# A change to a kernel

A Trainium2 kernel in raw Bass. Each change is traced through the code before it is run; then its result is given, and at the end why.

## The inputs

The reference program's inputs, by name, type and shape:

~~~text
L0_attn_x: float32 [4, 1024, 512]
L0_attn_Wq: float32 [512, 512]
L0_attn_Wk: float32 [512, 512]
L0_attn_Wv: float32 [512, 512]
L0_attn_Wo: float32 [512, 512]
L0_attn_rms_w: float32 [512]
L0_ffn_W_syn: float32 [2048, 512]
L0_ffn_b_syn: float32 [2048]
L0_ffn_W_out: float32 [512, 2048]
L0_ffn_b_out: float32 [512]
L0_ffn_gamma: float32 [512]
L0_ffn_beta: float32 [512]
~~~

## The kernel

This version passes the check below. Parts that the changes do not touch are left out, as marked.

~~~python
from contextlib import ExitStack
import concourse.bass as bass
from concourse import mybir
F32 = mybir.dt.float32
F16 = mybir.dt.float16
BF16 = mybir.dt.bfloat16
I32 = mybir.dt.int32
ALU = mybir.AluOpType
ACT = mybir.ActivationFunctionType
AX = mybir.AxisListType
P = 128
E = 512
H, DH = 16, 32
HG = H // 4
N = 2048
KB = E // P
NB = N // P
TOPK = max(1, int(N * (1.0 - 0.9)))
NT = 32
CHUNKS = 8
RING = 5
XS = 256.0
WS = 2.0 ** 14
AS = 256.0
QS = 32.0
# ... lines 26 to 34 left out
def build(nc, x, Wq, Wk, Wv, Wo, rms_w, W_syn, b_syn, W_out, b_out, gamma, beta,
          t_rot, t_dmask, t_qdec, t_kdec, t_rc, t_keep, t_ident, t_iota, out):
    ctx = ExitStack()
    with ctx:
        def sb(name, shape, dt):
            return ctx.enter_context(nc.sbuf_tensor(name, shape, dt))[:]
# ... lines 41 to 46 left out
        woutT = sb("woutT", [P, NB, E], F16)
        wo = sb("wo", [P, 2, KB, E], F16)
        rot = sb("rot", [P, CHUNKS, 3, 8], F32)
        dmask = sb("dmask", [P, H, P], F32)
        qdec = sb("qdec", [P, HG, P], F32)
        kdec = sb("kdec", [P, H], F32)
        rc = sb("rc", [P, CHUNKS, HG], F32)
        keep = sb("keep", [P, CHUNKS], F32)
        ident = sb("ident", [P, P], F32)
        ident16 = sb("ident16", [P, P], F16)
# ... lines 57 to 63 stand in the diff
        gam = sb("gam", [P, E], F32)
        bet = sb("bet", [P, E], F32)
# ... lines 66 to 69 left out
        hT = area1[:, 3 * N:4 * N].bitcast(F16).rearrange("p (b t) -> p b t", t=P)
        area2 = sb("area2", [P, 3 * KB * E], F32)
# ... lines 72 to 77 stand in the diff
        unused = Pr.rearrange("p r j c -> p (r j c)").bitcast(F16)
        pair_c = sb("pair_c", [P, 2 * E], F32)
# ... lines 80 to 83 left out
        xr, xn = xrn[:, :, 0, :], xrn[:, :, 1, :]
# ... lines 85 to 87 left out
        aT = pair_a[:, 0:E].rearrange("p (g c) -> p g c", g=HG)
        sq = pair_a[:, E:2 * E].rearrange("p (g c) -> p g c", g=HG)
        weighed = [Pr[:, 0], Pr[:, 1], aT, sq]
        state = sb("state", [P, P], F32)
# ... lines 92 to 98 stand in the diff
        st6 = sb("st6", [P, 2, 6], F32)
        seed6 = sb("seed6", [P, 4, 6], F32)
        c = sb("c", [P, 64], F32)
        names = {}
        def col(name, n=1):
            k = names.setdefault(name, sum(m for m in widths.values()))
            widths.setdefault(name, n)
            return c[:, k:k + n]
        widths = {}
        mv, ve, r256, nm = col("mv", 2), col("ve"), col("r256"), col("nm")
        mvD, veD, rD = col("mvD", 2), col("veD"), col("rD")
        mrD = col("mrD")
        veR, rstdR = col("veR"), col("rstdR")
        mhalf, half = col("mhalf"), col("half")
        xsum, xmean, xvar, eps_x = (col(k) for k in ("xsum", "xmean", "xvar", "eps_x"))
        ysum, ymean, yvar, eps_y = (col(k) for k in ("ysum", "ymean", "yvar", "eps_y"))
        none_left, crowded = col("none_left"), col("crowded")
        nt0, nt1, pre, nt2, t2 = (col(k) for k in ("nt0", "nt1", "pre", "nt2", "t2"))
        s1, s2, s3, rank, val, m8, fail, thr = (col(k) for k in ("s1", "s2", "s3", "rank", "val", "m8", "fail", "thr"))
        ndh, noff, vq = col("ndh"), col("noff"), col("vq")
        gs, so, ppp = col("gs"), col("so"), col("ppp")
# ... lines 120 to 126 stand in the diff
        rmsw = sb("rmsw", [P, KB], F32)
        syn_thr, out_thr = (pc[:, 21:22], pc[:, 22:23]), (pc[:, 46:47], pc[:, 47:48])
# ... lines 129 to 131 left out
        woutT32 = woutT.rearrange("p b n -> p (b n)").bitcast(F32)
        syn_in = [woutT32[:, 0:N], woutT32[:, N:2 * N], area1[:, 0:N], area1[:, N:2 * N]]
        out_in = [hl.rearrange("p a n -> p (a n)").bitcast(F32), area1[:, 3 * N:4 * N], syn_in[0], syn_in[1]]
        qkv_in = area2.rearrange("p (m b d) -> p m b d", m=3, b=KB)
# ... lines 136 to 141 left out
        rows4 = ctx.enter_context(nc.psum_tensor("rows4", [P, HG * 512], F32))[:]
        sbank = [rows4[:, i * 512:(i + 1) * 512] for i in range(HG)]
        p_av = sbank[3]
        p_ffn, p_wo = pb("p_ffn"), pb("p_wo")
# ... lines 146 to 149 left out
        half_ffn = [p_ffn[:, 0:E // 2], p_av[:, 0:E // 2]]
        h_flips = [proj[0], proj[1], sbank[1], sbank[2]]
        rowsums = {"syn": p_wo[:, 8:12], "out": p_wo[:, 16:20]}
        S = {k: sem(k) for k in (
            *(f"{w}_loaded{q}" for w in ("syn", "out") for q in range(4)), *(f"qkv_loaded{m}" for m in range(3)),
            "synT0", "synT2", "syn_flip", "syn_flat1", "syn_flat3", "x_flip", *(f"outT{q}" for q in range(4)),
            "ident_loaded", "ident16_ready", "rot_loaded", "b_loaded", "bb_loaded", "rows_loaded", "tables_loaded", "dmask_loaded", "wo_loaded", "constants",
            "qkv_abs", "row_ready", "row_top", "row_all", "qkv_scale", "qkv_whi0", "qkv_whi1", "qkv_whi2", "qkv_wlo",
            "bsyn_max", "bout_ready", "syn_abs", "syn_absv", "syn_sum", "syn_thr", "syn_sign", "syn_tern",
            "out_abs", "out_sum", "out_mean", "out_thr", "out_sign", *(f"out_tern{q}" for q in range(4)), "gb_scale", "gb_ready", "wo_scaled", "wo_abs", "wo_factor", "wo_high", "wo_low", "spread", "spread_root",
# ... lines 160 to 166 stand in the diff
            "ffn_done", "y_ready", "yst", "rD_ready", "yn_ready", "yg_ready", "out_ready", "out_stored", "seed", "passed")}
        block = ctx.enter_context(nc.Block())
# ... lines 169 to 173 left out
        def wait(eng, name, tile, per, n):
            value = tile.n * per + n
            if value <= 0:
                return
            eng.wait_ge(S[name], value)
        def apart(eng):
            eng.sem_inc(S["passed"], 1)
        def slot(ring, t):
            return ring[:, t.n % RING, :]
# ... lines 183 to 191 left out
        T28, T29, T30, T31 = Tile(NT // 2 - 2, 0), Tile(NT // 2 - 2, 1), Tile(NT // 2 - 1, 0), Tile(NT // 2 - 1, 1)
# ... lines 193 to 316 left out
        def _(act):
# ... lines 318 to 336 left out
            def qkv_high(m):
                act.wait_ge(S["qkv_scale"], m + 1)
                nc.scalar.activation(wqkv[:, 0, :, m * E:(m + 1) * E], qkv_in[:, m], ACT.Copy,
                                     scale=pc[:, 36 + m:37 + m]).then_inc(S[f"qkv_whi{m}"], 1)
# ... lines 341 to 362 left out
            def out_mean():
# ... lines 364 to 366 left out
            def qkv_out(b, m):
# ... lines 368 to 372 left out
                nc.scalar.activation(dst, proj[(b.par + m) % 2], ACT.Copy,
                                     scale=QS / (WS * XS)).then_inc(S["qkv_out"], 1)
# ... lines 375 to 383 left out
            def row_shift(a):
                wait(act, "r256_ready", a, 1, 1)
                nc.scalar.activation(nm, xmean, ACT.Copy, scale=r256).then_inc(S["nm_ready"], 1)
            def out_stats(d):
                wait(act, "y_ready", d, 1, 1)
                nc.scalar.activation(ymean, ysum, ACT.Copy, scale=-1.0 / E).then_inc(S["yst"], 1)
                wait(act, "yst", d, 4, 1)
                nc.scalar.activation(dump_y, net(d), ACT.Square, bias=ymean, accum_out=yvar).then_inc(S["yst"], 1)
                wait(act, "yst", d, 4, 2)
                nc.scalar.activation(veD, yvar, ACT.Identity, scale=1.0 / E, bias=eps_y).then_inc(S["yst"], 1)
            def out_shift(d):
                wait(act, "rD_ready", d, 1, 1)
                nc.scalar.activation(mrD, ymean, ACT.Copy, scale=rD).then_inc(S["yst"], 1)
            def state_scaled(t):
# ... lines 398 to 401 left out
                for g in range(HG):
                    head = slice(g * DH, (g + 1) * DH)
                    nc.scalar.activation(kvs[:, head], state[:, head], ACT.Copy,
                                         scale=rc[:, t.n % CHUNKS, g:g + 1]).then_inc(S["kvs_ready"], 1)
# ... lines 406 to 408 left out
            def guess_moved(t):
                wait(act, "sum1", t, 1, 1)
                wait(act, "nt_step", t, 5, 1)
                nc.scalar.activation(nt1, s1, ACT.Identity, scale=ndh, bias=pre).then_inc(S["nt_step"], 1)
            def guess_settled(t):
# ... lines 414 to 417 left out
                nc.scalar.activation(nt2, s2, ACT.Identity, scale=ndh, bias=pre).then_inc(S["nt_step"], 1)
                wait(act, "nt_step", t, 5, 4)
                nc.scalar.activation(t2, nt2, ACT.Copy, scale=-1.0).then_inc(S["nt_step"], 1)
            def normalised(a):
                wait(act, "nm_ready", a, 1, 1)
                wait(act, "y_ready", a, 1, -RING + 1)
# ... lines 424 to 432 left out
            def qk_high(b):
                for m in range(2):
                    wait(act, "rot_step", b, 4, 4)
                    wait(act, "kST" if m else "qST", b, 16, 0)
                    nc.scalar.activation(qks[:, m, 0], qk[:, b.par, m * E:(m + 1) * E], ACT.Copy).then_inc(S["qk_hi"], 1)
            def syn_flat(q):
                for g in range(4):
                    act.wait_ge(S["syn_flip"], 2 * q - 2 + g + 1)
                    nc.scalar.activation(wsynT[:, 4 * q + g].rearrange("p k t -> p (k t)"), flips[q][g],
                                         ACT.Copy).then_inc(S["syn_flat3"], 1)
            def prologue():
                first, second = Tile(0, 0), Tile(0, 1)
                act.dma_start(ident, t_ident).then_inc(S["ident_loaded"], 16)
# ... lines 446 to 471 left out
                syn_flat(3)
# ... lines 473 to 481 stand in the diff
                wait(act, "av_done", t, 1, 0)
# ... lines 483 to 486 left out
            def third_count(t):
                wait(act, "nt_step", t, 5, 5)
                if t.n == NT - 1:
# ... lines 490 to 494 left out
            def hidden_high(u, src):
                wait(act, "h_ready", u, 1, 1)
# ... lines 497 to 499 left out
                nc.scalar.activation(hl[:, 0, :], src, ACT.Copy).then_inc(S["hi_ready"], 1)
            def out_normalised(d):
                wait(act, "yst", d, 4, 4)
                nc.scalar.activation(net(d), net(d), ACT.Identity, scale=rD, bias=mrD).then_inc(S["yn_ready"], 1)
            def attention_out(t):
                wait(act, "av_done", t, 1, 1)
                wait(act, "al_ready", t, 1, 0)
                nc.scalar.activation(aT, heads_out, ACT.Copy).then_inc(S["aT_ready"], 1)
                wait(act, "ss_done", t, 1, 0)
                nc.scalar.activation(sq, heads_out, ACT.Square).then_inc(S["sq_ready"], 1)
# ... lines 510 to 532 left out
            def second_step():
# ... lines 534 to 548 left out
                sign("out", out_in[1], signs_b, out_thr[1])
                act.wait_ge(S["outT0"], 16)
# ... lines 551 to 556 stand in the diff
                if t.n == 0:
                    first_step()
# ... lines 559 to 576 left out
                qkv_out(b, 2)
                state_scaled(t)
# ... lines 579 to 590 stand in the diff
                wait(act, "ffn_done", T31, 1, 0)
                nc.scalar.activation(hT[:, 4 * q:4 * q + 4, :].rearrange("p b t -> p (b t)"), h_flips[q],
                                     ACT.Copy).then_inc(S["hq_high"], 1)
            def last_steps():
# ... lines 595 to 597 left out
                diagonal(T30)
                second_count(T31)
                guess_settled(T31)
                attention_high(T30)
# ... lines 602 to 608 stand in the diff
                last_high(0)
                last_high(1)
                out_normalised(T29)
                out_stats(T30)
                last_high(2)
                last_high(3)
                out_shift(T30)
                out_normalised(T30)
# ... lines 617 to 620 left out
        def _(pool):
            nc.gpsimd.memset(mhalf, -0.5).then_inc(S["constants"], 1)
            nc.gpsimd.memset(half, 0.5).then_inc(S["constants"], 1)
            nc.gpsimd.memset(ones, 1.0).then_inc(S["constants"], 1)
            nc.gpsimd.memset(ones16, 1.0).then_inc(S["constants"], 1)
# ... lines 626 to 631 left out
            def low_half(a):
                wait(pool, "xn_ready", a, 1, 1)
                wait(pool, "xh_ready", a, 1, 1)
                nc.gpsimd.tensor_tensor(xhl[:, 1, :], slot(xn, a), xhl[:, 0, :], ALU.subtract).then_inc(S["xl_ready"], 1)
# ... lines 636 to 642 stand in the diff
                q4 = qk[:, b.par, :].rearrange("p (h a e) -> p h a e", a=2, e=16)
                r4 = rt.rearrange("p (h a e) -> p h a e", a=2, e=8)
                cos = trig[:, 0, :].unsqueeze(1).unsqueeze(1).to_broadcast([P, 2 * H, 2, 8])
                for a_ in range(2):
                    sn = trig[:, 1 + a_, :].unsqueeze(1).to_broadcast([P, 2 * H, 8])
# ... lines 648 to 651 left out
            def rotary_added(b):
# ... lines 653 to 655 left out
                nc.gpsimd.tensor_tensor(q4[:, :, :, 0:8], q4[:, :, :, 0:8], r4, ALU.add).then_inc(S["rot_step"], 1)
# ... lines 657 to 663 left out
            def q_joined(t):
                wait(pool, "qST", t, 16, 16)
                wait(pool, "inter_done", t, 1, -1)
                nc.gpsimd.tensor_tensor(qTd, qkT[:, 0, 0], qkT[:, 0, 1], ALU.add).then_inc(S["qT_joined"], 1)
            def prologue():
# ... lines 669 to 686 left out
                pool.wait_ge(S["spread"], 1)
                nc.gpsimd.tensor_tensor(pc[:, 55:56], pc[:, 52:53], half, ALU.pow).then_inc(S["spread_root"], 1)
            def root_of_squares(u):
                wait(pool, "veR_ready", u, 1, 1)
                nc.gpsimd.tensor_tensor(rstdR, veR, mhalf, ALU.pow).then_inc(S["rstdR_ready"], 1)
# ... lines 692 to 695 left out
            def attention_low(u):
                wait(pool, "ah_ready", u, 1, 1)
                wait(pool, "w_out", u, 1, 2 if u.n < NT - 1 else 1)
                nc.gpsimd.tensor_tensor(ahl[:, 1], aT, ahl[:, 0], ALU.subtract).then_inc(S["al_ready"], 1)
# ... lines 700 to 705 left out
            def squares_added(t):
                wait(pool, "sq_ready", t, 1, 1)
                nc.gpsimd.tensor_tensor(sq[:, 0:2, :], sq[:, 0:2, :], sq[:, 2:4, :], ALU.add).then_inc(S["sq_sum"], 1)
                wait(pool, "sq_sum", t, 2, 1)
                nc.gpsimd.tensor_tensor(sq[:, 0, :], sq[:, 0, :], sq[:, 1, :], ALU.add).then_inc(S["sq_sum"], 1)
# ... lines 711 to 713 left out
            def out_added(d):
                wait(pool, "yg_ready", d, 1, 1)
                wait(pool, "att_added", d, 1, 1)
                if d.n < NT - 3:
                    wait(pool, "out_stored", d, 16, 0)
                nc.gpsimd.tensor_tensor(final(d), net(d), slot(xr, d), ALU.add).then_inc(S["out_ready"], 1)
            def out_threshold():
                pool.wait_ge(S["out_mean"], 1)
                nc.gpsimd.tensor_scalar(out_thr[0], scale_out, 1e-8, 0.5, ALU.add, ALU.mult).then_inc(S["out_thr"], 1)
                pool.wait_ge(S["out_thr"], 1)
                nc.gpsimd.tensor_scalar(out_thr[1], out_thr[0], -1.0, 1.0, ALU.mult, ALU.mult).then_inc(S["out_thr"], 1)
            def step(pool, i, p):
# ... lines 726 to 731 left out
                wait(pool, "kv_done", t, 1, 0)
                if t.n == 0:
                    pool.wait_ge(S["tables_loaded"], 5 * 16)
                nc.gpsimd.tensor_tensor(vd.rearrange("p (h e) -> p h e", h=H),
# ... lines 736 to 744 stand in the diff
                    power(r256, ve, "r256_ready")
                if t.n == 0:
                    out_threshold()
# ... lines 748 to 755 stand in the diff
                    wait(pool, "ln_stat", a, 4, 4)
# ... lines 757 to 763 stand in the diff
                    squares_added(t)
# ... lines 765 to 768 left out
                if t.n == 0:
                    rotary(b)
                    rotary_added(b)
                    pool.wait_ge(S["bb_loaded"], 3 * 16)
                    nc.gpsimd.tensor_scalar(boutx, boutx, XS, 1.0, ALU.mult, ALU.mult).then_inc(S["bout_ready"], 1)
                    pool.wait_ge(S["bout_ready"], 1)
# ... lines 775 to 783 left out
            def last_steps():
                wait(pool, "h_ready", T30, 1, 1)
# ... lines 786 to 805 left out
        def _(pe):
            after = {(1, 0): ("qkv_out", 2), (1, 1): ("qkv_out", 3), (0, 3): ("qkv_out", 6), (0, 4): ("qkv_out", 5),
                     (1, 3): ("z_out", 4), (1, 4): ("z_out", 3)}
            def row_flipped(k):
# ... lines 810 to 815 left out
                nc.tensor.transpose(p_ffn[0:1, at:at + P], pc[:, c0:c0 + 1], ident).then_inc(S["row_ready"], 1)
            def row_spread(k):
                pe.wait_ge(S["row_top"], k + 1)
                spread = p_wo[:, k:k + 1] if k < 4 else p_ffn[:, 0:1]
                nc.tensor.matmul(spread, ones[0:1, :], tops[0:1, k:k + 1], start=True,
                                 stop=True).then_inc(S["row_all"], 1)
            def sums_spread(w):
# ... lines 823 to 828 left out
                nc.tensor.matmul(rowsums[w], ones, pc[:, c0:c0 + 4], start=True, stop=True).then_inc(S[f"{w}_sum"], 1)
            def syn_flipped(q):
                for g in range(4):
                    if q == 3:
                        pe.wait_ge(S["syn_flat1"], g + 1)
                    for k in range(KB):
                        at = slice(g * E + k * P, g * E + (k + 1) * P)
                        for n, signs in enumerate((syn_other[q], syn_t[q])):
                            pe.wait_ge(S["syn_sign"], q - 1 + n + 1)
                            last = nc.tensor.matmul(flips[q][g][:, k * P:(k + 1) * P], signs[:, at], ident16,
                                                    start=n == 0, stop=n == 1)
                    last.then_inc(S["syn_flip"], 1)
            def x_flipped(a):
                for l, name in enumerate(("xh_ready", "xl_ready")):
                    wait(pe, name, a, 1, 1)
                    for k in range(KB):
                        last = nc.tensor.matmul(x_flips[a.n][l][:, k * P:(k + 1) * P], xhl[:, l, k * P:(k + 1) * P],
                                                ident16, start=True, stop=True)
                    last.then_inc(S["x_flip"], 1)
            def projection(b, n, between=None):
# ... lines 849 to 858 left out
                if n < 3:
                    halves = ((0, 0), (1, 0), (0, 1)) if b.n == 0 else ((0, 0), (0, 1), (1, 0))
                    terms = [(k, l, w) for l, w in halves for k in range(KB)] if b.n == 0 else [
# ... lines 862 to 873 left out
                for m, (k, w) in enumerate(pairs):
# ... lines 875 to 878 left out
                    last = nc.tensor.matmul(bank, xT[:, b.par, k, :], w, start=m == 0, stop=m == len(pairs) - 1)
                last.then_inc(S["qkv_done" if n < 3 else "z_done"], 1)
# ... lines 881 to 914 left out
            def head_out(b, i):
                return sbank[i][rows32((i - b) % 4), 0:P]
            def scores(t):
                wait(pe, "qST", t, 16, 16)
                wait(pe, "kST", t, 16, 16)
# ... lines 920 to 925 stand in the diff
                            last = nc.tensor.matmul(sbank[i][:, b * P:(b + 1) * P], qkT[rows32(i), 1, l, b, :],
                                                    qkT[rows32(i), 0, m, b, :], start=l + m == 0, stop=l == 1)
                last.then_inc(S["scores_done"], 1)
            def values(t):
                wait(pe, "P_ready", t, 4, 4)
                for b in range(HG):
                    for i in range(HG):
                        h = 4 * b + i
                        last = nc.tensor.matmul(head_out(b, i), v[:, t.par, h * DH:(h + 1) * DH], weighed[i][:, b, :],
                                                start=t.n == 0, stop=True, skip_group_check=True)
                last.then_inc(S["av_done"], 1)
            def earlier_values(t):
# ... lines 938 to 940 left out
                for b in range(HG):
                    for i in range(HG):
                        last = nc.tensor.matmul(head_out(b, i), state[rows32(i), b * DH:(b + 1) * DH], qTd[rows32(i), b, :],
                                                start=True, stop=False, skip_group_check=True)
                last.then_inc(S["inter_done"], 1)
            def state_added(t):
                wait(pe, "vd_ready", t, 1, 1)
                wait(pe, "sq_ready", t, 1, 1)
                for h in range(H):
                    b, i = h // 4, h % 4
                    last = nc.tensor.matmul(sbank[2][rows32(i), b * DH:(b + 1) * DH],
                                            qk[:, t.par, E + h * DH:E + (h + 1) * DH],
                                            vd[:, h * DH:(h + 1) * DH], start=True, stop=True)
# ... lines 954 to 973 stand in the diff
                for q in (0, 2, 3):
                    pe.wait_ge(S[f"outT{q}"], 16)
                for k in range(2 * NB):
# ... lines 977 to 980 left out
                    if k == NB:
                        wait(pe, "loT", d, 16, 16)
                    for cols in (slice(0, P), slice(2 * P, E)):
                        nc.tensor.matmul(p_ffn[:, cols], hT[:, k, :], woutT[:, k % NB, cols],
                                         start=k == 0 and cols.start == 0, stop=False, skip_group_check=True)
                pe.wait_ge(S["outT1"], 16)
                for k in range(2 * NB):
                    last = nc.tensor.matmul(p_ffn[:, P:2 * P], hT[:, k, :], woutT[:, k % NB, P:2 * P],
                                            start=False, stop=k == 2 * NB - 1, skip_group_check=True)
                last.then_inc(S["ffn_done"], 1)
            def network_low(d, between=None):
                wait(pe, "loT", d, 16, 16)
# ... lines 993 to 1011 stand in the diff
                nc.tensor.matmul(sbank[0][:, 0:1], sq[:, 0, :], ones[:, 0:1], start=True, stop=True).then_inc(S["ss_done"], 1)
# ... lines 1013 to 1043 left out
            def last_failures():
                wait(pe, "fail_ready", T31, 1, 1)
# ... lines 1046 to 1052 stand in the diff
                wait(pe, "z_out", T31, 4, 4)
                wait(pe, "P_ready", T31, 4, 4)
                for k in range(4):
                    last = nc.tensor.transpose(h_flips[q][:, k * P:(k + 1) * P],
                                               z[:, 1, (4 * q + k) * P:(4 * q + k + 1) * P], ident)
                last.then_inc(S["hq_flip"], 1)
            def last_network(q, name):
                pe.wait_ge(S[name], q + 1)
                wait(pe, "y_ready", T31, 1, 0)
# ... lines 1062 to 1068 left out
            def last_halves():
                pe.wait_ge(S["hq_low"], 4)
                for l in range(2):
                    for at in (0, NB):
                        for k in range(NB - 4, NB):
                            last = network_half(at, k, l)
                    last.then_inc(S["ffn_done"], 1)
# ... lines 1076 to 1101 left out
        def _(dve):
            done = [0]
            def then(ins):
                done[0] += 1
                ins.then_inc(S["seed"], 1)
                dve.wait_ge(S["seed"], done[0])
# ... lines 1108 to 1118 left out
            def qkv_factor(m):
                dve.wait_ge(S["row_all"], m + 1)
                bound, pow_, scale = pc[:, 27 + m:28 + m], pc[:, 33 + m:34 + m], pc[:, 36 + m:37 + m]
# ... lines 1122 to 1124 left out
                nc.vector.tensor_scalar(scale, scale, WS, None, ALU.mult).then_inc(S["qkv_scale"], 1)
            def qkv_weights():
# ... lines 1127 to 1141 left out
                then(nc.vector.tensor_scalar(ppp, ppp, QS ** -3, None, ALU.mult))
# ... lines 1143 to 1147 left out
            def wo_factor():
                dve.wait_ge(S["row_all"], 5)
                then(nc.vector.tensor_scalar(pc[:, 59:60], p_ffn[:, 0:1], 1e-30, None, ALU.max))
# ... lines 1151 to 1156 stand in the diff
                dve.wait_ge(S["qkv_scale"], m + 1)
                nc.vector.scalar_tensor_tensor(wqkv[:, 1, :, m * E:(m + 1) * E], qkv_in[:, m], pc[:, 36 + m:37 + m],
                                               wqkv[:, 0, :, m * E:(m + 1) * E], ALU.mult,
                                               ALU.subtract).then_inc(S["qkv_wlo"], 1)
            def biases():
                dve.wait_ge(S["b_loaded"], 16)
                then(nc.vector.tensor_reduce(pc[:, 40:41], bs16, AX.X, ALU.max))
                then(nc.vector.tensor_reduce(pc[:, 42:43], bs16, AX.X, ALU.min))
                then(nc.vector.tensor_scalar(pc[:, 42:43], pc[:, 42:43], -1.0, None, ALU.mult))
                nc.vector.tensor_tensor(pc[:, 40:41], pc[:, 40:41], pc[:, 42:43], ALU.max).then_inc(S["bsyn_max"], 1)
# ... lines 1167 to 1190 left out
            def row_stats(a):
                dve.wait_ge(S[f"x_loaded{a.par}"], a.half * 16 + 16)
                nc.vector.bn_stats(st6[:, 0, :], slot(xr, a)).then_inc(S["ln_stat"], 1)
# ... lines 1194 to 1196 left out
                nc.vector.tensor_scalar(ve, mv[:, 1:2], LN_EPS, 1.0 / (XS * XS), ALU.add, ALU.mult).then_inc(S["ln_stat"], 2)
# ... lines 1198 to 1200 left out
            def z_chunk(b, n):
# ... lines 1202 to 1204 left out
                nc.vector.scalar_tensor_tensor(z[:, b.par, n * 512:(n + 1) * 512], proj[(b.par + 3 + turn(b, n)) % 2], gs,
                                               gb[:, n * 512:(n + 1) * 512], ALU.mult, ALU.add).then_inc(S["z_out"], 1)
# ... lines 1207 to 1209 left out
            def prologue():
# ... lines 1211 to 1213 left out
                nc.vector.tensor_copy(ident16, ident).then_inc(S["ident16_ready"], 1)
# ... lines 1215 to 1233 left out
                nc.vector.tensor_scalar(pc[:, 52:53], pc[:, 51:52], 1e-30, None, ALU.max).then_inc(S["spread"], 1)
# ... lines 1235 to 1238 left out
                nc.vector.scalar_tensor_tensor(nt0, pc[:, 55:56], -1.2816, pc[:, 56:57], ALU.mult,
                                               ALU.add).then_inc(S["guess_ready"], 1)
                wo_factor()
            def wo_high():
                dve.wait_ge(S["wo_factor"], 1)
                nc.vector.tensor_scalar(wo[:, 0], wo_in, pc[:, 58:59], None, ALU.mult).then_inc(S["wo_high"], 1)
            def wo_low():
                dve.wait_ge(S["wo_high"], 1)
                dve.wait_ge(S["wo_factor"], 1)
                nc.vector.scalar_tensor_tensor(wo[:, 1], wo_in, pc[:, 58:59], wo[:, 0], ALU.mult,
                                               ALU.subtract).then_inc(S["wo_low"], 1)
            def ternary_of_signs(q, n):
                dve.wait_ge(S["out_sign"], n)
                if q < 3:
                    nc.vector.tensor_tensor(out_t[q], out_t[q], signs_b, ALU.add).then_inc(S[f"out_tern{q}"], 1)
                else:
                    for l in range(2):
                        part = out_t[q][:, l * N // 2:(l + 1) * N // 2]
                        nc.vector.tensor_tensor(part, part, halves_3[l], ALU.add).then_inc(S["out_tern3"], 1)
            def probs(t, i):
                wait(dve, "scores_done", t, 1, 1)
                if i < 2:
                    wait(dve, *(("sum2", t, 1, 1) if t.n == NT - 1 else ("sum3", t, 1, 1)))
                else:
                    wait(dve, "al_ready", t, 1, 0)
                    wait(dve, "ss_done", t, 1, 0)
                nc.vector.scalar_tensor_tensor(weighed[i], sbank[i].rearrange("p (b c) -> p b c", b=HG), ppp, dmask4[:, i],
# ... lines 1266 to 1288 stand in the diff
                wait(dve, "top_step", t, 12, 0)
                for n in range(4 * k, 4 * k + 4):
                    nc.vector.max(cand[:, 0, 8 * n:8 * n + 8], masked[:, n * SEG:(n + 1) * SEG]).then_inc(S["seg_done"], 1)
            def flags(u, counted):
                wait(dve, "fail_all", u, 1, 1)
                nc.vector.tensor_copy(failint[0:1, 0:1], counted).then_inc(S["fail_count"], 1)
            def state_moved(u):
                wait(dve, "kv_done", u, 1, 1)
                wait(dve, "kvs_ready", u, 4, 4)
                kp = keep[:, u.n % CHUNKS:u.n % CHUNKS + 1]
                nc.vector.scalar_tensor_tensor(state, sbank[2][:, 0:P], kp, kvs, ALU.mult, ALU.add).then_inc(S["state_ready"], 1)
            def mean_square(u):
                wait(dve, "ss_done", u, 1, 1)
                nc.vector.tensor_scalar(veR, sbank[0][:, 0:1], 1.0 / E, LN_EPS, ALU.mult, ALU.add).then_inc(S["veR_ready"], 1)
            def threshold(u):
                wait(dve, "fail_count", u, 1, 1)
# ... lines 1305 to 1324 left out
            def next_guess(u):
                nc.vector.tensor_scalar(vq, val, -0.25, None, ALU.mult).then_inc(S["guess_step"], 1)
                wait(dve, "guess_step", u, 1, 1)
                nc.vector.scalar_tensor_tensor(nt0, nt0, 0.75, vq, ALU.mult, ALU.add).then_inc(S["guess_ready"], 1)
            def hidden(u, dst):
                wait(dve, "thr_ready", u, 1, 1)
                nc.vector.scalar_tensor_tensor(dst, z[:, u.par, :], thr, z[:, u.par, :], ALU.is_ge,
# ... lines 1332 to 1338 stand in the diff
                    dve.wait_ge(S["out_tern1"], 1)
                wait(dve, "yst", d, 4, 0)
                nc.vector.scalar_tensor_tensor(net(d), p_ffn, so, slot(xn, d), ALU.mult, ALU.add,
                                               accum_out=ysum).then_inc(S["y_ready"], 1)
# ... lines 1343 to 1348 left out
            def selection(t, between=None):
                wait(dve, "sum3", t, 1, 1)
                nc.vector.tensor_scalar(rank, s3, -0.5, TOPK - N / 2, ALU.mult, ALU.add).then_inc(S["top_step"], 1)
# ... lines 1352 to 1370 left out
                nc.vector.tensor_scalar(failed, none_left, crowded, None, ALU.max).then_inc(S["fail_ready"], 1)
# ... lines 1372 to 1393 left out
            def following_step():
# ... lines 1395 to 1408 left out
                probs(t, 2)
# ... lines 1410 to 1415 stand in the diff
                attention_added(u)
                selection(t)
                z_chunk(b, 2)
            def step(dve, i, p):
# ... lines 1420 to 1423 left out
                z_chunk(t, 3)
# ... lines 1425 to 1440 stand in the diff
                    return
# ... lines 1442 to 1461 left out
            def last_low(q):
                dve.wait_ge(S["hq_high"], q + 1)
                nc.vector.tensor_tensor(hT[:, NB + 4 * q:NB + 4 * q + 4, :].rearrange("p b t -> p (b t)"), h_flips[q],
                                        hT[:, 4 * q:4 * q + 4, :].rearrange("p b t -> p (b t)"),
                                        ALU.subtract).then_inc(S["hq_low"], 1)
            def last_steps():
# ... lines 1468 to 1475 stand in the diff
                network_out(T29)
                attention_normalised(T30)
# ... lines 1478 to 1485 left out
                attention_added(T30)
# ... lines 1487 to 1493 stand in the diff
                last_hidden(0)
                network_out(T30)
# ... lines 1496 to 1500 left out
                last_low(2)
# ... lines 1502 to 1508 stand in the diff
                    nc.vector.scalar_tensor_tensor(part, half_ffn[l], so, part, ALU.mult, ALU.add).then_inc(S["y_ready"], 1)
                    wait(dve, "y_ready", T31, 1, l + 1)
# ... lines 1511 to 1514 left out
                wait(dve, "rD_ready", T30, 1, 1)
                nc.vector.tensor_scalar(veD, mvD[:, 1:2], LN_EPS * XS * XS, None, ALU.add).then_inc(S["half_stat"], 1)
                nc.vector.scalar_tensor_tensor(last, last, mvD[:, 0:1], gam, ALU.subtract, ALU.mult).then_inc(S["t_ready"], 1)
                dve.wait_ge(S["t_ready"], 1)
                wait(dve, "rD_ready", T31, 1, 1)
                wait(dve, "att_added", T31, 1, 1)
                nc.vector.scalar_tensor_tensor(last, last, rD, slot(xr, T31), ALU.mult, ALU.add).then_inc(S["out_ready"], 1)
# ... lines 1522 to 1570 left out
~~~

## The check

Each version is built for the chip and then run in the instruction-level simulator with its race detector on. The run must end, and the outputs must be finite and agree with the reference within bounds. A version can fail by a data race, a semaphore race, a deadlock, NaN or inf, wrong values, a read of memory that it has not written, or a refusal by the build. The simulator fills memory that was never written with NaN and refuses most reads of bytes that still belong to an earlier tile. The race detector takes semaphore waits and drains, with what follows from them, as order. Queue order serves between TensorE's matmuls and transposes, except in the row-tile case below; on another engine it does not order a compute instruction's write after an earlier compute instruction's read, whatever the distance. It also counts as data races, when nothing orders them, two engines on one PSUM bank and 32-partition quadrant, reads included; two matmuls from different row tiles of one tiling mode into one bank and quadrant; and two Pool instructions in which different Q7 cores both read or both write the same 16 partitions, the cores being counted from each operand's start partition. A wait on an engine's compute instruction covers its earlier compute instructions. Most reads of SBUF or PSUM bytes last written under another tensor's name are refused, padding included.

## Change 1, to the kernel above

~~~diff
--- before.py
+++ after.py
@@ -57,7 +57,7 @@
         iota = sb("iota", [P, RANKS], F32)
         ones = sb("ones", [P, P], F32)
         ones16 = sb("ones16", [P, P], BF16)
-        diag = sb("diag", [P, P], BF16)
+        diag = sb("diag", [P, P], F32)
         ahl = sb("ahl", [P, 2, KB, P], F16)
         gb = sb("gb", [P, N], F32)
         boutx = sb("boutx", [P, E], F32)
@@ -72,6 +72,7 @@
         qks = area2[:, 2048:3072].bitcast(F16).rearrange("p (m l n) -> p m l n", m=2, l=2)
         qkT = area2[:, 3072:4096].bitcast(F16).rearrange("p (m l b c) -> p m l b c", m=2, l=2, b=HG)
         qTd = area2[:, 4096:4608].rearrange("p (g c) -> p g c", g=HG)
+        dump_x, dump_y = (area2[:, 4608 + 256 * n:4864 + 256 * n].bitcast(BF16) for n in range(2))
         qk = area2[:, 0:2048].rearrange("p (r n) -> p r n", r=2)
         v = sb("v", [P, 2, E], F32)
         Pr = sb("Pr", [P, 2, 4, P], F32)
@@ -92,7 +93,6 @@
         kvs = sb("kvs", [P, P], F32)
         pair_b = sb("pair_b", [P, 2 * E], F32)
         y, o = pair_b[:, 0:E], pair_b[:, E:2 * E]
-        dump_x, dump_y = sb("dump_x", [P, E], BF16), sb("dump_y", [P, E], BF16)
         cand = sb("cand", [P, 2, SEGS * 8], F32)
         top = sb("top", [P, RANKS], F32)
         sel = sb("sel", [P, RANKS], F32)
@@ -120,7 +120,7 @@
         scale_syn, scale_out = col("scale_syn"), col("scale_out")
         fb8 = col("fb8", 8)
         tops = col("tops", 5)
-        step_up, mant, att_factor, wo_back = col("step_up"), col("mant"), col("att_factor"), col("wo_back")
+        wo_back, wo_units, out_units = col("wo_back"), col("wo_units"), col("out_units")
         failed = fail.bitcast(BF16)[:, 0:1]
         failint = sb("failint", [P, 1], I32)
         pc = sb("pc", [P, 64], F32)
@@ -160,7 +160,7 @@
             "x_loaded0", "x_loaded1", "ln_stat", "r256_ready", "nm_ready", "xn_ready", "xh_ready", "xl_ready", "xT_ready",
             "qkv_done", "z_done", "qkv_out", "z_out", "rot_step", "vd_ready", "beta_added", "xnb_ready",
             "qT_joined", "qTd_ready", "qk_hi", "qk_lo", "qST", "kST", "scores_done", "P_ready", "inter_done", "av_done",
-            "aT_ready", "factor_step", "diag_ready", "factors_spread", "an_ready", "ah_ready", "al_ready", "sq_ready", "kv_done", "ss_done", "veR_ready", "rstdR_ready", "wo_done", "att_added",
+            "aT_ready", "units_ready", "wo_seeded", "ffn_seeded", "diag_ready", "factors_spread", "an_ready", "ah_ready", "al_ready", "sq_ready", "kv_done", "ss_done", "veR_ready", "rstdR_ready", "wo_done", "att_added",
             "sq_sum", "kvs_ready", "state_ready",
             "guess_step", "guess_ready", "sum1", "sum2", "sum3", "nt_step", "w_out", "seg_done", "top_step",
             "hq_ready", "hq_flip", "hq_high", "hq_low", "half_stat", "t_ready", "fail_ready", "fail_all", "fail_count", "general", "thr_ready", "h_ready", "hi_ready", "lo_ready", "hiT", "loT",
@@ -473,9 +473,21 @@
                 wo_rows()
                 sums("out", (2, 3, 1, 0))
             def diagonal(u):
-                wait(act, "factor_step", u, 3, 1)
+                wait(act, "rstdR_ready", u, 1, 1)
                 wait(act, "factors_spread", u, 1, 0)
-                nc.scalar.activation(diag, ident, ACT.Copy, scale=step_up).then_inc(S["diag_ready"], 1)
+                nc.scalar.activation(diag, ident, ACT.Copy, scale=rstdR).then_inc(S["diag_ready"], 1)
+            def projection_seeded(u):
+                wait(act, "att_added", u, 1, 0)
+                if u.n == 1:
+                    act.wait_ge(S["bb_loaded"], 3 * 16)
+                    act.wait_ge(S["wo_factor"], 1)
+                nc.scalar.activation(p_wo, bet, ACT.Copy, scale=wo_units).then_inc(S["wo_seeded"], 1)
+            def network_seeded(d):
+                wait(act, "y_ready", d, 1, 0)
+                if d.n == 1:
+                    act.wait_ge(S["bout_ready"], 1)
+                    act.wait_ge(S["units_ready"], 1)
+                nc.scalar.activation(p_ffn, boutx, ACT.Copy, scale=out_units).then_inc(S["ffn_seeded"], 1)
             def first_count(t):
                 wait(act, "guess_ready", t, 1, 1)
                 wait(act, "z_out", t, 4, 4)
@@ -551,6 +563,7 @@
                 sign("out", out_in[1], out_t[1], out_thr[0])
                 normalised(a)
                 attention_out(t)
+                projection_seeded(t)
                 qk_high(b)
             def step(act, i, p):
                 a, b, t, u, d = (stage(i, p, k) for k in (2, 1, 0, -1, -2))
@@ -579,12 +592,14 @@
                 if a:
                     row_stats(a)
                 out_stats(d)
+                network_seeded(u)
                 if a:
                     row_shift(a)
                     normalised(a)
                 attention_out(t)
                 out_shift(d)
                 out_normalised(d)
+                projection_seeded(t)
                 qk_high(b)
             def last_high(q):
                 act.wait_ge(S["hq_flip"], q + 1)
@@ -602,7 +617,9 @@
                 hidden_high(T30, z[:, 0, :])
                 third_count(T31)
                 out_stats(T29)
+                network_seeded(T30)
                 attention_out(T31)
+                projection_seeded(T31)
                 out_shift(T29)
                 diagonal(T31)
                 attention_high(T31)
@@ -636,7 +653,8 @@
             def biases(a):
                 wait(pool, "xl_ready", a, 1, 1)
                 nc.gpsimd.tensor_tensor(slot(xn, a), slot(xn, a), boutx, ALU.add).then_inc(S["xnb_ready"], 1)
-                nc.gpsimd.tensor_tensor(slot(xr, a), slot(xr, a), bet, ALU.add).then_inc(S["beta_added"], 1)
+                if a.n == 0:
+                    nc.gpsimd.tensor_tensor(slot(xr, a), slot(xr, a), bet, ALU.add).then_inc(S["beta_added"], 1)
             def rotary(b):
                 wait(pool, "qkv_out", b, 3, 2)
                 trig = rot[:, b.n % CHUNKS]
@@ -736,9 +754,6 @@
                                         v[:, t.par, :].rearrange("p (h e) -> p h e", h=H),
                                         kdec.unsqueeze(2).to_broadcast([P, H, DH]), ALU.mult).then_inc(S["vd_ready"], 1)
                 if t.n == 1:
-                    wait(pool, "h_ready", u, 1, 1)
-                    biases(t)
-                if t.n == 1:
                     q_joined(t)
                 if a and t.n < 2:
                     wait(pool, "ln_stat", a, 4, 4)
@@ -748,8 +763,6 @@
                 if u:
                     hidden_low(u, z[:, u.par, :])
                     attention_low(u)
-                if t.n == 2:
-                    biases(t)
                 if t.n > 1:
                     rotary(b)
                 if a and t.n > 1:
@@ -757,7 +770,7 @@
                     power(r256, ve, "r256_ready")
                 if d:
                     out_root(d)
-                if t.n > 1:
+                if b.n == NT - 1:
                     biases(b)
                 if t.n == 1:
                     rotary(b)
@@ -920,6 +933,8 @@
                 wait(pe, "sq_ready", t, 1, 0)
                 wait(pe, "state_ready", t, 1, 0)
                 wait(pe, "veR_ready", t, 1, 0)
+                wait(pe, "fail_count", t, 1, 0)
+                wait(pe, "an_ready", t, 1, 0)
                 for b in range(HG):
                     for l, m in ((0, 0), (0, 1), (1, 0)):
                         for i in range(HG):
@@ -954,20 +969,18 @@
                 last.then_inc(S["kv_done"], 1)
             def failures(u):
                 wait(pe, "fail_ready", u, 1, 1)
-                if u.n == 0:
-                    pe.wait_ge(S["out_mean"], 1)
-                wait(pe, "att_added", u, 1, 0)
-                nc.tensor.matmul(p_wo[:, 0:1], ones16, failed, start=True, stop=True).then_inc(S["fail_all"], 1)
+                wait(pe, "sq_ready", u, 1, 1)
+                nc.tensor.matmul(sbank[1][:, 0:1], ones16, failed, start=True, stop=True).then_inc(S["fail_all"], 1)
             def factors_spread(u):
                 wait(pe, "diag_ready", u, 1, 1)
-                nc.tensor.matmul(p_wo[:, P:2 * P], ones16, diag, start=True, stop=True).then_inc(S["factors_spread"], 1)
+                nc.tensor.matmul(sbank[2][:, P:2 * P], ones, diag, start=True, stop=True).then_inc(S["factors_spread"], 1)
             def network_high(d, between=None, at=10):
                 wait(pe, "hiT", d, 16, 16)
-                wait(pe, "y_ready", d, 1, 0)
+                wait(pe, "ffn_seeded", d, 1, 0)
                 for k in range(NB):
                     if k == at and between:
                         between()
-                    nc.tensor.matmul(p_ffn, hT[:, k, :], woutT[:, k, :], start=k == 0, stop=False)
+                    nc.tensor.matmul(p_ffn, hT[:, k, :], woutT[:, k, :], start=False, stop=False, skip_group_check=True)
             def first_network(u):
                 d = Tile(0, 0)
                 wait(pe, "hiT", d, 16, 16)
@@ -993,19 +1006,23 @@
                 for k in range(NB):
                     if k == 4 and between:
                         between()
-                    last = nc.tensor.matmul(p_ffn, hT[:, NB + k, :], woutT[:, k, :], start=False, stop=k == NB - 1)
+                    last = nc.tensor.matmul(p_ffn, hT[:, NB + k, :], woutT[:, k, :], start=False, stop=k == NB - 1,
+                                            skip_group_check=True)
                 last.then_inc(S["ffn_done"], 1)
             def attention_projected(u, between=None):
                 wait(pe, "ah_ready", u, 1, 1)
                 if u.n == 0:
                     pe.wait_ge(S["wo_low"], 1)
+                    pe.wait_ge(S["out_mean"], 1)
+                wait(pe, "wo_seeded", u, 1, 0)
                 terms = [(l, w, g) for l, w in ((0, 0), (0, 1), (1, 0)) for g in range(HG)]
                 for m, (l, w, g) in enumerate(terms):
                     if l and g == 0 and between:
                         between()
                     if l and g == 0:
                         wait(pe, "al_ready", u, 1, 1)
-                    last = nc.tensor.matmul(p_wo, ahl[:, l, g, :], wo[:, w, g, :], start=m == 0, stop=m == len(terms) - 1)
+                    last = nc.tensor.matmul(p_wo, ahl[:, l, g, :], wo[:, w, g, :], start=m == 0 and u.n == 0,
+                                            stop=m == len(terms) - 1, skip_group_check=True)
                 last.then_inc(S["wo_done"], 1)
             def squares_summed(t):
                 wait(pe, "sq_sum", t, 2, 2)
@@ -1046,7 +1063,7 @@
                 wait(pe, "veR_ready", T31, 1, 1)
                 nc.tensor.matmul(sbank[0][:, 1:2], ones16, failed, start=True, stop=True).then_inc(S["fail_all"], 1)
             def last_sums():
-                wait(pe, "att_added", T31, 1, 0)
+                wait(pe, "sq_ready", T31, 1, 1)
                 factors_spread(T31)
             def last_flipped(q):
                 pe.wait_ge(S["hq_ready"], q + 1)
@@ -1151,6 +1168,7 @@
                 pow2(pc[:, 60:61], pc[:, 59:60])
                 then(nc.vector.reciprocal(pc[:, 58:59], pc[:, 60:61]))
                 then(nc.vector.tensor_scalar(wo_back, pc[:, 60:61], 1.0 / (AS * WS), None, ALU.mult))
+                then(nc.vector.tensor_scalar(wo_units, pc[:, 58:59], AS * WS, None, ALU.mult))
                 nc.vector.tensor_scalar(pc[:, 58:59], pc[:, 58:59], WS, None, ALU.mult).then_inc(S["wo_factor"], 1)
             def qkv_low(m):
                 dve.wait_ge(S[f"qkv_whi{m}"], 1)
@@ -1266,23 +1284,14 @@
                                                ALU.mult, ALU.mult).then_inc(S["P_ready"], 1)
             def attention_added(u):
                 wait(dve, "wo_done", u, 1, 1)
-                wait(dve, "beta_added", u, 1, 1)
-                wait(dve, "factor_step", u, 3, 3)
-                nc.vector.scalar_tensor_tensor(slot(xr, u), p_wo, att_factor, slot(xr, u), ALU.mult,
+                if u.n == 0:
+                    wait(dve, "beta_added", u, 1, 1)
+                nc.vector.scalar_tensor_tensor(slot(xr, u), p_wo, wo_back, slot(xr, u), ALU.mult,
                                                ALU.add).then_inc(S["att_added"], 1)
-            def factors(u):
-                wait(dve, "rstdR_ready", u, 1, 1)
-                wait(dve, "diag_ready", u, 1, 0)
-                nc.vector.tensor_scalar(step_up.bitcast(I32), rstdR.bitcast(I32), 0x7F800000, None,
-                                        ALU.bitwise_and).then_inc(S["factor_step"], 1)
-                nc.vector.tensor_scalar(mant.bitcast(I32), rstdR.bitcast(I32), 0x007FFFFF, 0x3F800000, ALU.bitwise_and,
-                                        ALU.bitwise_or).then_inc(S["factor_step"], 1)
-                wait(dve, "factor_step", u, 3, 2)
-                nc.vector.tensor_scalar(att_factor, mant, wo_back, None, ALU.mult).then_inc(S["factor_step"], 1)
             def attention_normalised(u):
                 wait(dve, "factors_spread", u, 1, 1)
                 wait(dve, "aT_ready", u, 1, 1)
-                spread = p_wo[:, P:2 * P].unsqueeze(1).to_broadcast([P, HG, P])
+                spread = sbank[2][:, P:2 * P].unsqueeze(1).to_broadcast([P, HG, P])
                 nc.vector.scalar_tensor_tensor(aT, spread, AS, aT, ALU.mult, ALU.mult).then_inc(S["an_ready"], 1)
             def segments(t, k):
                 wait(dve, "w_out", t, 1, 1)
@@ -1332,7 +1341,8 @@
                                                ALU.mult).then_inc(S["h_ready"], 1)
             def network_out(d):
                 wait(dve, "ffn_done", d, 1, 1)
-                wait(dve, "xnb_ready", d, 1, 1)
+                if d.n == 0:
+                    wait(dve, "xnb_ready", d, 1, 1)
                 if d.n < NT - 3:
                     wait(dve, "out_ready", d, 1, 0)
                 if d.n == 0:
@@ -1410,6 +1420,8 @@
                 dve.wait_ge(S["out_mean"], 1)
                 then(nc.vector.scalar_tensor_tensor(so, scale_out, 0.5 * XS / 16384.0, pc[:, 43:44], ALU.mult,
                                                     ALU.mult))
+                then(nc.vector.tensor_scalar(so, so, 1e-20, None, ALU.max))
+                nc.vector.reciprocal(out_units, so).then_inc(S["units_ready"], 1)
                 probs(t, 3)
                 ternary_of_signs(1, 9)
                 z_chunk(b, 1)
@@ -1425,16 +1437,12 @@
                 if t.n > 2:
                     state_moved(u)
                     mean_square(u)
-                flags(u, p_wo[0:1, 0:1])
+                flags(u, sbank[1][0:1, 0:1])
                 if t.n <= 2:
                     state_moved(u)
                     mean_square(u)
-                if t.n > 2:
-                    factors(u)
                 threshold(u)
                 next_guess(u)
-                if t.n <= 2:
-                    factors(u)
                 hidden(u, z[:, u.par, :])
                 if t.n == 1:
                     following_step()
@@ -1468,8 +1476,7 @@
                 z_chunk(T31, 3)
                 state_moved(T30)
                 mean_square(T30)
-                flags(T30, p_wo[0:1, 0:1])
-                factors(T30)
+                flags(T30, sbank[1][0:1, 0:1])
                 threshold(T30)
                 next_guess(T30)
                 hidden(T30, z[:, 0, :])
@@ -1487,7 +1494,6 @@
                 segments(T31, 2)
                 segments(T31, 3)
                 selection(T31, lambda: mean_square(T31))
-                factors(T31)
                 attention_normalised(T31)
                 flags(T31, sbank[0][0:1, 1:2])
                 threshold(T31)
@@ -1502,7 +1508,7 @@
                 last_low(3)
                 attention_added(T31)
                 last = net(T31)
-                wait(dve, "xnb_ready", T31, 1, 1)
+                dve.wait_ge(S["xnb_ready"], 2)
                 for l in range(2):
                     part = last[:, l * E // 2:(l + 1) * E // 2]
                     wait(dve, "ffn_done", T31, 1, l + 1)
~~~

### Trace

1. Hunks in order.
- `diag` goes from BF16 to F32.
- `dump_x`, `dump_y` move into `area2`; their `sb` lines go.
- Columns `wo_units`, `out_units` and semaphores `units_ready`, `wo_seeded`, `ffn_seeded` come; `factor_step` goes.
- ACT: `diagonal` scales by `rstdR`; new `projection_seeded` writes `p_wo`, new `network_seeded` writes `p_ffn`.
- Pool: `biases` adds `bet` only for tile 0; in `step` the hunks leave it called for `b.n == NT - 1`.
- PE: `scores` waits on `fail_count`, `an_ready`; `failures` writes `sbank[1][:, 0:1]`; `factors_spread` writes `sbank[2][:, P:2 * P]`; `network_high` and `attention_projected` lose `start`; `last_sums` waits on `sq_ready`.
- DVE: `wo_units`, `out_units` are made; `factors` goes; `attention_added` uses `wo_back`; `flags` and `attention_normalised` read the new banks; the `xnb_ready` waits change.

2. Dumps. `area2` has 3·4·512 = 6144 columns. `dump_x` is 4608:4864 and `dump_y` 4864:5120, each 512 bf16, clear of `qTd` (4096:4608). They overlay `qkv_in[:, 2]` (4096:6144). The first `dump_y` write follows `y_ready` of tile 0, long after `qkv_low`. The first write of `dump_x` is left out, so its order against `qkv_low(2)` cannot be checked.

3. Do the seeds survive? The Trainium skill, PSUM, states that ScalarE writes leave the written-bits alone, that a matmul without the first flag adds where the bit is set, and that the first flag clears the bits of the whole bank on the quadrants written.
- `p_wo`: tile 0 starts with `start=m == 0 and u.n == 0` and writes all 512 columns on 128 partitions, so all bits end set. `failures` and `factors_spread` have left this bank. `row_spread` (k < 4) and `sums_spread` belong to setup, and `pe.wait_ge(S["out_mean"], 1)` puts the last `rowsums` use before tile 0. Tiles 1 to 31 therefore add onto `bet·wo_units`.
- Scale: `wo_units` = AS·WS/pow2 and `wo_back` = pow2/(AS·WS); the product is 1. `wo_units` is formed before `pc[:, 58:59]` is multiplied by WS, and `then` orders it ahead of `wo_factor`.
- `p_ffn`: `first_network` starts once (`k == 0 and cols.start == 0`), and the columns 0:128, 256:512 and 128:256 are all written afterwards, so all bits are set. `out_units·so` = 1, both made after the `max` with 1e-20. The callers of `row_flipped` and `row_spread(4)` are left out; `wo_factor` consumes their result in the prologue.

4. Seed counts. `projection_seeded` runs for tile 1 in `second_step`, for each later `t` in `step`, and for T31: the seed of tile n is increment n, and PE waits `wo_seeded` ≥ n (0 skipped, 31 last). It waits `att_added` ≥ n, the DVE read of tile n−1. `network_seeded(u)` follows `out_stats(d)`; at t = 2 it seeds tile 1, at t = 30 tile 29, then T30. PE waits `ffn_seeded` ≥ d.n, and ACT waits `y_ready` ≥ d.n, the read of `p_ffn` by `network_out(d−1)`. T31 gets no seed; its bias comes from `biases(b)` at b.n = 31, the second `xnb_ready`, matching `wait_ge(S["xnb_ready"], 2)`. The call of `biases` for tile 0 and the `start` of `network_half` are left out. The ACT seed and the next matmul are ordered by the wait, which closes the bank conflict.

5. Deadlock? `projection_seeded(t)` needs `attention_added(t−1)`, which needs `attention_projected(t−1)` and the seed from step t−1. In `last_steps`, `projection_seeded(T31)` stands before `out_shift(T29)` and needs `attention_added(T30)`; DVE puts that after `network_out(T29)` and `attention_normalised(T30)`, and `attention_high(T30)` is earlier on ACT. No printed wait points back at a later ACT instruction. The new waits in `scores(t)` ask for `flags(t−1)` and `attention_normalised(t−1)`; whether PE issues `failures(t−1)` and `factors_spread(t−1)` before `scores(t)` depends on the PE step, which is left out.

6. `rstdR`, read moved from DVE to ACT. Pool rewrites it in `root_of_squares(u+1)` after `veR_ready` ≥ u+2. That follows `ss_done(u+1)`, `sq_ready(u+1)`, and `attention_out(u+1)` on ACT. `attention_out(u+1)` waits `av_done`, which follows `scores(u+1)`, whose new `an_ready` ≥ u+1 follows `factors_spread(u)` and `diag_ready(u)`. That chain orders the rewrite.

7. `sbank[1]` column 0. `failures(u)` waits `sq_ready` ≥ u+1, which covers both ACT reads of `heads_out`; `probs(u, 1)` lies before `values(u)` through `P_ready`. DVE `flags(u)` reads quadrant 0, and `scores(u+1)` waits `fail_count` ≥ u+1. Its `start=True` clears the bank's bits, and `scores` and `earlier_values` restart their own. Does `earlier_values(u+1)` write earlier? Scores fill columns 0:128 of each bank and `values` waits `P_ready`, so `earlier_values` must follow `scores` of its tile. For T30 then `h_flips[2]`: `last_flipped` waits `P_ready` of T31, which follows `scores(T31)`.

8. `sbank[2][:, P:2 * P]`. `factors_spread(u)` writes all four quadrants. The other reader of this bank is `state_moved(u)`, DVE on `sbank[2][:, 0:P]`; the Trainium skill, PSUM, says disjoint columns of one bank and quadrant still collide. The matmul waits `diag_ready(u)` ← `rstdR_ready(u)` ← `veR_ready(u)` ← `mean_square(u)`. In both branches, and for T30, `state_moved(u)` stands directly before `mean_square(u)`, and a wait on a DVE compute instruction covers the earlier compute ones. The same chain passes `ss_done(u)` and `sq_ready(u)`, covering ACT's reads. The read in `attention_normalised(u)` is ordered before `scores(u+1)` by `an_ready`; `state_added(u+1)` comes later still, behind `sq_ready(u+1)`. For T31, `last_flipped(3)` writes this bank after `hq_ready` ≥ 4; `last_hidden(0)` stands after `attention_normalised(T31)` on DVE, so the wait covers it.

9. Row tiles. `earlier_values` and `scores` write `sbank[i]` from row tile i in another tiling; `failures` and `factors_spread` use the full array, and semaphore chains through DVE and ACT separate them from those writes.

10. Operands and values. `ones` and `diag` are both F32; the output is 128 columns. `spread` now holds the full `rstdR` per token, so `aT` becomes aT·rstd·AS and `wo_back` alone undoes the scales; an RMS-normalised value is at most √512·256 ≈ 5800, inside fp16. The ACT Copy writes fp32 to PSUM, a legal 4-byte write. `attention_normalised` has one PSUM tensor input. SBUF shrinks by 2 KiB and grows by 256 bytes.

11. Removed Pool waits. The dropped `biases` calls took `xl_ready` waits and, at t.n = 1, an `h_ready` wait. The callers of `low_half` are left out, so a rewrite of `xhl` relying on them cannot be traced. `wait(dve, "diag_ready", u, 1, 0)` guarded only `step_up`, which is gone. `network_out(d)` loses `xnb_ready`, which covered `xn_ready(d)`; `ffn_done(d)` follows the hidden values of tile d, which follow its projection and so `normalised(d)`.

12. Weighing. The printed lines show no certain fault. The riskiest new access is the `factors_spread` write into `sbank[2]`, closed by `state_moved(u)` preceding `mean_square(u)` and by `wait(pe, "an_ready", t, 1, 0)`. The open points are the unseen PE order, the first `dump_x` write over `qkv_in`, and the dropped Pool waits. The forecast is a pass, with a data race as the next most likely result.

Verdict before the run: it passes the check (chance of passing: 57 in 100).

### Result

The version passed the check. It also gave the right result on a Trainium2 chip.

## Why change 1 passed

A near version failed with a data race:

~~~text
PsumBankConflict: PSUM bank conflict (core 0): PE WRITE(rows4) and the earlier DVE READ(rows4) both use PSUM bank 3, partitions 0-31, and nothing orders them: the earlier instruction is DVE instruction #237 and engine PE is only synchronized with DVE instructions through #236.
Prior Instruction I-13310 : DVE TensorCopy wait:S[fail_all]>=3 out=[dt.int32@failint_set:[[1, 1], [1, 1]]] in=[dt.float32@rows4_set+512:[[2048, 1], [1, 1]]]  update:S[fail_count]++1
[cut]
~~~

From that version to this one:

~~~diff
--- before.py
+++ after.py
@@ -974,5 +974,5 @@
             def factors_spread(u):
                 wait(pe, "diag_ready", u, 1, 1)
-                nc.tensor.matmul(sbank[1][:, P:2 * P], ones, diag, start=True, stop=True).then_inc(S["factors_spread"], 1)
+                nc.tensor.matmul(sbank[2][:, P:2 * P], ones, diag, start=True, stop=True).then_inc(S["factors_spread"], 1)
             def network_high(d, between=None, at=10):
                 wait(pe, "hiT", d, 16, 16)
@@ -1292,5 +1292,5 @@
                 wait(dve, "factors_spread", u, 1, 1)
                 wait(dve, "aT_ready", u, 1, 1)
-                spread = sbank[1][:, P:2 * P].unsqueeze(1).to_broadcast([P, HG, P])
+                spread = sbank[2][:, P:2 * P].unsqueeze(1).to_broadcast([P, HG, P])
                 nc.vector.scalar_tensor_tensor(aT, spread, AS, aT, ALU.mult, ALU.mult).then_inc(S["an_ready"], 1)
             def segments(t, k):
~~~

The easiest place to break was the bank for the new `factors_spread` write. The Trainium skill, PSUM, gives the rule: two engines on one bank and 32-partition quadrant collide even on disjoint columns.

The near version put the spread in `sbank[1][:, P:2 * P]`, the bank that `flags(u, sbank[1][0:1, 0:1])` reads. The message names that read: I-13310 waits `fail_all` ≥ 3 and reads `rows4_set+512`, so it is `flags` of tile 2, issued in step t.n = 3. The printed text does not show the PE instruction; `factors_spread` is the only PE write that differs between the two versions, and the wait chain below places it at tile 2.

That matmul is ordered only through `diag_ready`, `rstdR_ready` and `veR_ready` back to `mean_square(u)`. Under `if t.n > 2:`, `mean_square(u)` stands directly before `flags`. So PE is synchronized through #236 and the read is #237. Under `if t.n <= 2:`, `flags` comes first and is covered, which is why tiles 0 and 1 raised nothing.

This version writes `sbank[2][:, P:2 * P]`. For tiles 0 to 30, the last DVE reader of that bank before the write is `state_moved(u)`, which stands before `mean_square(u)` in both branches, so the same chain covers it. The earlier read in `probs(u, 2)` is covered through `P_ready`, `av_done`, `sq_ready` and `ss_done`. `wait(pe, "an_ready", t, 1, 0)` orders the read of the spread before the next `scores`.

The trace in hindsight. Two statements are inexact, and neither changes the conclusion. Step 7 gives the columns of `scores` as 0:128, but `sbank[i][:, b * P:(b + 1) * P]` with b from 0 to 3 fills 0:512. Step 8 calls `state_moved(u)` the other reader of `sbank[2]` and misses `probs(u, 2)`, which also reads it on DVE. Step 8 decided it: the chain from `diag_ready` back to `mean_square(u)`, with `state_moved(u)` ahead of it. The near version's message shows that this chain ends exactly at `mean_square`.

These steps rested on left-out lines: 2 (first `dump_x` write), 3 (placing of `row_flipped` and `row_spread`), 4 (tile-0 `biases`, `start` of `network_half`), 5 (PE step order), 7 (order of `earlier_values`, inferred), 8 for T31 (body of `last_hidden`) and 11 (callers of `low_half`). The pass settles these for the simulated run: no race, no deadlock, values within bounds. The right result on the chip agrees with step 3 that the seeds are added to.

To carry over. When a small matmul output moves to free columns of a PSUM bank already in use, list every other engine's access to that bank and quadrant. Then check, in each branch of the step order, that each one that comes before the matmul stands at or before its engine's instruction where the matmul's wait chain ends, and that each later one is ordered after the matmul.
